# A change to a kernel

A Trainium2 kernel in raw Bass. Each change is traced through the code before it is run; then its result is given, and at the end why.

## The inputs

From the reference program:

~~~python
kernel_name = 'mk_audio_tower_d1_tok_audfeat1024_r4_1b0c00'
~~~

The reference program's inputs, by name, type and shape:

~~~text
x: float32 [16, 375, 256]
L0_tok_W: float32 [256, 768]
L0_tok_b: float32 [256]
L0_attn_Wi: float32 [768, 256]
L0_attn_conv_w: float32 [384, 1, 4]
L0_attn_conv_b: float32 [384]
L0_attn_Wg: float32 [768, 384]
L0_attn_bg: float32 [768]
L0_attn_forget_base: float32 [384]
L0_attn_Wo: float32 [256, 384]
L0_ffn_w1: float32 [1024, 256]
L0_ffn_b1: float32 [1024]
L0_ffn_w2: float32 [256, 1024]
L0_ffn_b2: float32 [256]
~~~

## The kernel

This version passes the check below. Parts that the changes do not touch are left out, as marked.

~~~python
from contextlib import ExitStack
import concourse.bass as bass
from concourse import mybir
ALU = mybir.AluOpType
ACT = mybir.ActivationFunctionType
F32 = mybir.dt.float32
F32R = mybir.dt.float32r
P = 128
NSEQ = 16
T_IN = 375
DIM = 256
SHIFTS = (0, 3, 6)
T = T_IN - SHIFTS[-1]
TP = T + 1
TT = 123
NT = T // TT
KX = DIM // P
HID = 384
KH = HID // P
FF = 1024
KF = FF // P
PART = ((0, 6), (6, 8))
LAST_PART = ((0, 3), (3, 6), (6, 8))
TAPS = 4
NJ = len(SHIFTS) * KX
LN_EPS = 1e-5
BETA_EPS = 1e-6
GATE_C = -8.0
S_CONVW, S_CONVB, S_BG, S_BASE, S_B1 = 0, 12, 15, 21, 24
S_COLS = 32
SP_STEPS = 20
BANK_FG = (7, 0, 1, 5, 6, 4)
BANK_FG_FIRST = (5, 6, 7, 0, 1, 4)
BANK_T2 = (2, 3)
BANK_TOK = (7, 0, 1)
BANK_E = (5, 6, 4, 2, 3, 1, 5, 6)
BANK_T1 = (7, 0)
BANK_T1_FIRST = (5, 6)
BANK_T1_SECOND = (2, 3)
BANK_ALPHA = (2, 3)
BANK_E_NEXT_LAST = (7, 0, 1, 2, 3, 5, 6, 4)
BANK_ATT_LAST = (7, 0, 1)
BANK_T2_LAST = (7, 0)
BANK_E_LAST = (6, 4, 1, 2, 3, 5, 6, 4)
BANK_FFN_LAST = {-2: (2, 3, 5), -1: (7, 0, 1)}
BANK_U = (7, 0, 1)
BANK_GATE = (2, 3, 4)
GATE_ORDER = (2, 0, 1)
BANK_ATT = (5, 6, 4)
BANK_FFN = 2
def need(eng, sem, value):
    if isinstance(value, int) and value <= 0:
        return
    eng.wait_ge(sem, value)
def parts(n):
    return LAST_PART if at(n, NSEQ - 1) else PART
def fg_banks(n):
    return BANK_FG_FIRST if at(n, 0) or at(n, 1) else BANK_FG
def e_banks(n):
    return BANK_E_NEXT_LAST if at(n, NSEQ - 2) else BANK_E_LAST if at(n, NSEQ - 1) else BANK_E
def at(i, k):
    return isinstance(i, int) and i == k
def tower(nc, xT, wtokT, wiT, wgT, woT, w1T, w2T, params, rows, out):
    with ExitStack() as ctx:
        def sb(name, shape, dt=F32):
            return ctx.enter_context(nc.sbuf_tensor(name, shape, dt))
        def sem(name):
            return ctx.enter_context(nc.semaphore(name))
        ps = ctx.enter_context(nc.psum_tensor("ps", [P, 8, 512], F32))
        tok_wh, tok_wl = sb("tok_wh", [P, NJ, DIM], F32R), sb("tok_wl", [P, NJ, DIM], F32R)
        wi_h, wi_l = sb("wi_h", [P, KX, 2 * HID], F32R), sb("wi_l", [P, KX, 2 * HID], F32R)
# ... lines 72 to 75 left out
        stage_a, stage_b = sb("stage_a", [P, 2048]), sb("stage_b", [P, 2048])
        par = sb("par", [P, S_COLS])
        row = sb("row", [P, 2, DIM])
        alpha1 = sb("alpha1", [P, KF])
        alpha2 = sb("alpha2", [P, DIM])
        half_bg = sb("half_bg", [P, 2 * KH])
        decay_c = sb("decay_c", [P, KH])
        sp = sb("sp", [P, 6, KH])
        ident = sb("ident", [P, P])
        ones = sb("ones", [P, P])
        mhalf = sb("mhalf", [P, NT])
        ln_bias = sb("ln_bias", [P, 1])
        tok_raw = stage_a[:, 0:NJ * DIM].rearrange("p (j o) -> p j o", j=NJ)
        x_raw = sb("x_raw", [P, 2, KX, T_IN])
        x_h, x_l = sb("x_h", [P, KX, T_IN], F32R), sb("x_l", [P, KX, T_IN], F32R)
# ... lines 91 to 101 left out
        uc = sb("uc", [P, KH, T])
# ... lines 103 to 108 left out
        state = sb("state", [P, KH, T])
# ... lines 110 to 112 left out
        g_h, g_l = sb("g_h", [P, KF, T], F32R), sb("g_l", [P, KF, T], F32R)
# ... lines 114 to 117 left out
        out_stored = [sem("out_stored0"), sem("out_stored1")]
        consts_ready, ident_zero, ident_ready, pads_ready = (
            sem("consts_ready"), sem("ident_zero"), sem("ident_ready"), sem("pads_ready"))
        w_hi, w_lo, wg_lo = sem("w_hi"), sem("w_lo"), sem("wg_lo")
        sp_step, sp_exp = sem("sp_step"), sem("sp_exp")
        sign_part, signs_ready, w2_step = sem("sign_part"), sem("signs_ready"), sem("w2_step")
        folded = sem("folded")
        abs_ready, alpha_sum, alpha_ready = sem("abs_ready"), sem("alpha_sum"), sem("alpha_ready")
        x_hi, x_split = sem("x_hi"), sem("x_split")
        tok_done, h_ready = sem("tok_done"), sem("h_ready")
        bn_ready = [sem("bn_ready1"), sem("bn_ready2")]
        sums_ready, terms_ready = [sem("sums1"), sem("sums2")], [sem("terms1"), sem("terms2")]
        veps_ready, rstd_ready = [sem("veps1"), sem("veps2")], [sem("rstd1"), sem("rstd2")]
# ... lines 131 to 134 left out
        fg_done, tanh_ready = sem("fg_done"), sem("tanh_ready")
        decay_ready, sq_ready, ln_ready, beta_ready = (
            sem("decay_ready"), sem("sq_ready"), sem("ln_ready"), sem("beta_ready"))
        v_ready, xt_ready, scanned, y_ready, y_hi, y_lo = (
            sem("v_ready"), sem("xt_ready"), sem("scanned"), sem("y_ready"), sem("y_hi"), sem("y_lo"))
        att_done, h2_ready = sem("att_done"), sem("h2_ready")
        xn2_ready, t2_done, xb_hi, xb_lo = sem("xn2_ready"), sem("t2_done"), sem("xb_hi"), sem("xb_lo")
        ff1_done, g_ready, g_hi, g_lo = sem("ff1_done"), sem("g_ready"), sem("g_hi"), sem("g_lo")
        ffn_done, ffn_scaled, outb_ready, out_ready = (
            sem("ffn_done"), sem("ffn_scaled"), sem("outb_ready"), sem("out_ready"))
        def raw(a):
            return a.bitcast(F32)
# ... lines 147 to 154 left out
        def ffn_tile(n, t):
            if at(n, NSEQ - 2) or at(n, NSEQ - 1):
                return ps[0:TT, BANK_FFN_LAST[n - NSEQ][t], 0:DIM]
            return ps[0:TT, BANK_FFN:BANK_FFN + 2].rearrange("p b n -> p (b n)")[:, t * DIM:(t + 1) * DIM]
        def exists(i):
            return not isinstance(i, int) or 0 <= i < NSEQ
        block = ctx.enter_context(nc.Block())
        @block.sync
        def _(sp_eng):
            def load(n, p):
                need(sp_eng, x_split, n - 1)
                sp_eng.dma_start(x_raw[:, p], xT[n]).then_inc(in_x[p], 16)
            def store(n, p):
                need(sp_eng, out_ready, n + 1)
                sp_eng.dma_start(out[n], outb[0:TT, p]).then_inc(out_stored[p], 16)
            def store_tiles(n, p):
                for t in range(NT):
                    sp_eng.wait_ge(out_ready, n + 1 + t)
                    sp_eng.dma_start(out[n][:, t], outb[0:TT, p, t]).then_inc(out_stored[p], 16)
            load(0, 0)
            for k in (0, 1):
                cols = slice(k * NJ // 2 * DIM, (k + 1) * NJ // 2 * DIM)
                sp_eng.dma_start(stage_a[:, cols], wtokT[:, cols]).then_inc(in_tok[k], 16)
            sp_eng.dma_start(stage_b[:, 0:KX * 2 * HID], wiT).then_inc(in_wi, 16)
            load(1, 1)
            sp_eng.dma_start(stage_c[:, :], wgT).then_inc(in_wg, 16)
            sp_eng.wait_ge(w_hi, 2)
            sp_eng.wait_ge(w_lo, 2)
            sp_eng.dma_start(stage_a[:, :], w1T).then_inc(in_w1, 16)
            sp_eng.wait_ge(w_hi, 4)
            sp_eng.wait_ge(w_lo, 3)
            sp_eng.dma_start(stage_b[:, :], w2T).then_inc(in_w2, 16)
            sp_eng.wait_ge(wg_lo, KH)
            sp_eng.dma_start(stage_c[:, 0:KH * DIM], woT).then_inc(in_wo, 16)
            def body(i, p):
                if exists(i + 2):
                    load(i + 2, p)
                if exists(i - 1):
                    store(i - 1, 1 - p)
            steps(sp_eng, body)
            store_tiles(NSEQ - 1, (NSEQ - 1) % 2)
            sp_eng.wait_ge(out_stored[0], 16 * (NSEQ // 2))
            sp_eng.wait_ge(out_stored[1], 16 * (NSEQ // 2 - 1 + NT))
        @block.gpsimd
        def _(pool):
# ... lines 200 to 209 left out
            def split_x(n, p):
                pool.wait_ge(x_hi, n + 1)
                hi, lo = (x1_h, x1_l) if at(n, 1) else (x_h[:, :, :], x_l[:, :, :])
                pool.tensor_tensor(lo, x_raw[:, p], raw(hi), ALU.subtract).then_inc(x_split, 1)
            def rsqrt(n, which):
                pool.wait_ge(veps_ready[which], n + 1)
                pool.tensor_tensor(rstd[which][0:TT, :], var_eps[which][0:TT, :], mhalf[0:TT, :],
                                   ALU.pow).then_inc(rstd_ready[which], 1)
            def residual(n, p):
                rsqrt(n, 1)
                if not at(n, 0) and not at(n, 1):
                    pool.wait_ge(out_stored[p], 8 * (n - p))
                for t in range(NT):
                    ins = pool.tensor_tensor(outb[0:TT, p, t], h[0:TT, p, t], row[0:TT, 1], ALU.add)
                ins.then_inc(outb_ready, 1)
            def w2_signs():
                flat_sign = w2_sign[:, :, :].rearrange("p a b -> p (a b)")
                positive = g_h[:, :, :].rearrange("p a b -> p (a b)")[:, 0:KF * DIM]
                pool.wait_ge(in_w2, 16)
                pool.tensor_scalar(flat_sign, stage_b[:, :], 0.0, None, ALU.is_lt).then_inc(w2_step, 1)
                pool.tensor_scalar(positive, stage_b[:, :], 0.0, None, ALU.is_gt).then_inc(w2_step, 1)
                pool.wait_ge(w2_step, 2)
                pool.tensor_tensor(flat_sign, raw(positive), raw(flat_sign), ALU.subtract).then_inc(w2_step, 1)
                pool.wait_ge(w2_step, 3)
                pool.tensor_tensor(stage_b[:, :], stage_b[:, :], raw(flat_sign), ALU.mult).then_inc(w2_step, 1)
                pool.wait_ge(w2_step, 4)
            def fold_w2():
# ... lines 237 to 242 left out
            def fold_w1():
                pool.wait_ge(abs_ready, 1)
                pool.tensor_tensor(stage_a[:, 0:FF], stage_a[:, 0:FF], stage_a[:, FF:2 * FF],
                                   ALU.add).then_inc(folded, 1)
# ... lines 247 to 257 left out
            def finish(n, p):
                pool.wait_ge(outb_ready, n + 1)
                pool.wait_ge(ffn_scaled, n + 1)
                pool.tensor_tensor(outb[0:TT, p], outb[0:TT, p], ffn_s[0:TT], ALU.add).then_inc(out_ready, 1)
            def wg_low(k):
                pool.wait_ge(w_hi, 4)
                pool.tensor_tensor(wg_l[:, k], stage_c[:, k * 2 * HID:(k + 1) * 2 * HID], raw(wg_h[:, k]),
                                   ALU.subtract).then_inc(wg_lo, 1)
            split_x(0, 0)
            split_x(1, 1)
            wg_low(0)
            rsqrt(0, 0)
            wg_low(1)
            wg_low(2)
            pool.wait_ge(tok_done, 6)
            for padded in (u_h, u_l):
                pool.memset(raw(padded[:, :, T:TP]), 0.0).then_inc(pads_ready, 1)
            rsqrt(1, 0)
# ... lines 276 to 281 left out
        def _(act):
# ... lines 283 to 286 left out
            def hi_part(dst, src, arrived):
                act.wait_ge(arrived, 16)
                act.activation(dst, src, ACT.Copy).then_inc(w_hi, 1)
            def w1_magnitudes():
                act.wait_ge(signs_ready, 1)
                act.activation(stage_a[:, :], stage_a[:, :], ACT.Abs).then_inc(abs_ready, 1)
            def x_part(n, p):
                act.wait_ge(in_x[p], 8 * (n - p) + 16)
                if not at(n, 1):
                    need(act, tok_done, 3 * n)
                dst = x1_h if at(n, 1) else x_h[:, :, :]
                act.activation(dst, x_raw[:, p], ACT.Copy).then_inc(x_hi, 1)
# ... lines 299 to 311 left out
            def last_tap(n, chunks=range(KH)):
                for c in chunks:
                    act.wait_ge(gi_done, 6 * n + c + 1)
                    if c == 0:
                        need(act, v_ready, n)
                        need(act, u_lo, 3 * n)
                    act.activation(uc[:, c], ps[:, BANK_U[c], 0:T], ACT.Identity,
                                   scale=par[:, S_CONVW + TAPS * c + 3:S_CONVW + TAPS * c + 4],
                                   bias=par[:, S_CONVB + c:S_CONVB + c + 1]).then_inc(tap0_ready, 1)
            def gate_gelu(n, p, chunks=GATE_ORDER):
                act.wait_ge(gi_done, 6 * n + 2 * KH)
                need(act, y_ready, n - 1)
                for c in chunks:
                    act.activation(gate[:, p, c], ps[:, BANK_GATE[c], 0:T], ACT.Gelu).then_inc(gate_ready, 1)
            def u_parts(n, chunks=range(KH)):
                need(act, fg_done, 6 * n)
                for c in chunks:
                    act.wait_ge(taps, 9 * n + 3 * (c + 1) if at(n, 0) or at(n, 1) else 9 * n + 6 + c + 1)
                    act.activation(u_h[:, c, 0:T], uc[:, c], ACT.Copy).then_inc(u_hi, 1)
            def gates_tanh(n, ms=range(2 * KH)):
                for m in ms:
                    act.wait_ge(fg_done, 6 * n + m + 1)
                    if m == 0:
                        need(act, scanned, 3 * n)
                    if m == KH:
                        need(act, y_lo, n)
                    dst = decay[:, m] if m < KH else state[:, m - KH]
                    act.activation(dst, ps[:, fg_banks(n)[m], 0:T], ACT.Tanh, scale=0.5,
                                   bias=half_bg[:, m:m + 1]).then_inc(tanh_ready, 1)
            def xb_parts(n, banks=BANK_T2):
                for c in range(KX):
                    act.wait_ge(t2_done, 2 * n + c + 1)
                    if c == 0:
                        need(act, ff1_done, 8 * n)
                    act.activation(xb_h[:, c, 0:T], ps[:, banks[c], 0:T], ACT.Copy).then_inc(xb_hi, 1)
            def decays(n):
                act.preload_act_table_set("natural_log_exp_and_others")
                for c in range(KH):
                    if at(n, 0):
                        last_tap(1, [c])
                    act.wait_ge(tanh_ready, 6 * n + c + 1)
                    act.activation(decay[:, c], decay[:, c], ACT.Exp, scale=decay_c[:, c:c + 1],
                                   bias=decay_c[:, c:c + 1]).then_inc(decay_ready, 1)
                if at(n, 0):
                    u_parts(1, range(0, 2))
                if at(n, NSEQ - 1):
                    xb_parts(n - 1)
                else:
                    act.wait_ge(decay_ready, 3 * n + 3)
                    need(act, xt_ready, n)
                    act.activation(beta[:, :, :], decay[:, :, :], ACT.Square).then_inc(sq_ready, 1)
                if at(n, 0):
                    u_parts(1, range(2, 3))
                act.wait_ge(sq_ready, n + 1)
                act.activation(beta[:, :, :], beta[:, :, :], ACT.Ln, scale=-0.25,
                               bias=ln_bias[:, 0:1]).then_inc(ln_ready, 1)
                act.wait_ge(ln_ready, n + 1)
                act.activation(beta[:, :, :], beta[:, :, :], ACT.Exp, scale=0.5).then_inc(beta_ready, 1)
            def ffn_gelu(n, half, chunks=None):
                for c in chunks or range(*parts(n)[half]):
                    act.wait_ge(ff1_done, 8 * n + c + 1)
                    if c == parts(n)[half][0]:
                        need(act, g_lo, 2 * n if at(n, NSEQ - 1) else 2 * n - 1 + half)
                    act.activation(g[:, c], ps[:, e_banks(n)[c], 0:T], ACT.Gelu, scale=alpha1[:, c:c + 1],
                                   bias=par[:, S_B1 + c:S_B1 + c + 1]).then_inc(g_ready, 1)
            def ffn_hi(n, half):
                a, b = parts(n)[half]
                act.wait_ge(g_ready, 8 * n + b)
                need(act, ffn_done, n)
                act.activation(g_h[:, a:b], g[:, a:b],
                               ACT.Copy).then_inc(g_hi, 1)
            def y_part_chunk(n, c):
                act.wait_ge(y_ready, n + 1 + c)
                if c == 0:
                    act.wait_ge(att_done, 3 * n)
                act.activation(y_h[:, c], state[:, c], ACT.Copy).then_inc(y_hi, 1)
            def y_part(n):
                act.wait_ge(y_ready, n + 1)
                need(act, att_done, 3 * n)
                act.activation(y_h[:, :, :], state[:, :, :], ACT.Copy).then_inc(y_hi, 1)
# ... lines 392 to 397 left out
            def first(i, p):
                gates_tanh(0, range(KH))
                xa_parts(1, BANK_T1_SECOND)
                w1_magnitudes()
                gates_tanh(0, range(KH, 2 * KH))
                act.wait_ge(sp_step, SP_STEPS)
                decays(0)
                gate_gelu(1, 1)
                y_part(0)
                x_part(2, 0)
            def last(i, p):
                n = NSEQ - 1
                gates_tanh(n, range(KH))
                decays(n)
                act.preload_act_table_set("gelu_and_others")
                gates_tanh(n, range(KH, 2 * KH))
                ffn_gelu(n - 1, 0, range(0, 3))
                y_part_chunk(n, 0)
                ffn_gelu(n - 1, 0, range(3, 4))
                y_part_chunk(n, 1)
                ffn_gelu(n - 1, 0, range(4, 6))
                y_part_chunk(n, 2)
# ... lines 420 to 422 left out
            def body(i, p):
# ... lines 424 to 438 left out
                ffn_gelu(i - 1, 0, range(3, 6))
                ffn_gelu(i - 1, 1)
                y_part(i)
                ffn_hi(i - 1, 0)
                gate_gelu(i + 1, 1 - p, GATE_ORDER[:1])
                last_tap(i + 1)
                ffn_hi(i - 1, 1)
                gate_gelu(i + 1, 1 - p, GATE_ORDER[1:])
                if exists(i + 2):
                    x_part(i + 2, p)
                u_parts(i + 1)
            steps(act, body)
            n = NSEQ - 1
            xb_parts(n, BANK_T2_LAST)
            for part in range(len(parts(n))):
                ffn_gelu(n, part)
                ffn_hi(n, part)
        @block.vector
        def _(dve):
            step = [0]
            def sp_op(ins):
                step[0] += 1
                ins.then_inc(sp_step, 1)
                dve.wait_ge(sp_step, step[0])
            dve.wait_ge(in_par, 16)
            base = par[:, S_BASE:S_BASE + KH]
            sp_op(dve.tensor_scalar(sp[:, 0], base, -1.0, None, ALU.mult))
            sp_op(dve.tensor_tensor(sp[:, 1], base, sp[:, 0], ALU.max))
            sp_op(dve.tensor_scalar(half_bg[:, :], par[:, S_BG:S_BG + 2 * KH], 0.5, None, ALU.mult))
            def softplus():
                dve.wait_ge(sp_exp, 1)
                sp_op(dve.tensor_scalar(sp[:, 3], sp[:, 2], 2.0, None, ALU.add))
                sp_op(dve.reciprocal(sp[:, 4], sp[:, 3]))
                sp_op(dve.tensor_tensor(sp[:, 2], sp[:, 2], sp[:, 4], ALU.mult))
                sp_op(dve.tensor_tensor(sp[:, 3], sp[:, 2], sp[:, 2], ALU.mult))
                last = 9
                for k in range(last, 0, -1):
                    src = sp[:, 4] if k < last else sp[:, 5]
                    if k == last:
                        ins = dve.memset(sp[:, 5], 0.0)
                        ins.then_inc(sp_step, 1)
                        step[0] += 1
                        dve.wait_ge(sp_step, step[0])
                    sp_op(dve.scalar_tensor_tensor(out=sp[:, 4], in0=src, scalar=1.0 / (2 * k + 1), in1=sp[:, 3],
                                                   op0=ALU.add, op1=ALU.mult))
                sp_op(dve.scalar_tensor_tensor(out=sp[:, 4], in0=sp[:, 4], scalar=1.0, in1=sp[:, 2],
                                               op0=ALU.add, op1=ALU.mult))
                sp_op(dve.tensor_scalar(sp[:, 0], base, 0.0, 0.5 * GATE_C, ALU.max, ALU.mult))
                sp_op(dve.scalar_tensor_tensor(out=decay_c[:, :], in0=sp[:, 4], scalar=GATE_C, in1=sp[:, 0],
                                               op0=ALU.mult, op1=ALU.add))
                assert step[0] == SP_STEPS
            def lo_part(k, dst, src, hi):
                dve.wait_ge(w_hi, k)
                dve.tensor_tensor(dst, src, raw(hi), ALU.subtract).then_inc(w_lo, 1)
            def flat(a):
                return a[:, :, :].rearrange("p a b -> p (a b)")
            for k in (0, 1):
                js = slice(k * NJ // 2, (k + 1) * NJ // 2)
                lo_part(k + 1, tok_wl[:, js], tok_raw[:, js], tok_wh[:, js])
            lo_part(3, flat(wi_l), stage_b[:, 0:KX * 2 * HID], flat(wi_h))
            def w1_signs():
                dve.wait_ge(in_w1, 16)
                dve.tensor_scalar(flat(w1_sign), stage_a[:, :], 0.0, None, ALU.is_lt).then_inc(sign_part, 1)
                dve.wait_ge(sign_part, 1)
                dve.scalar_tensor_tensor(out=flat(w1_sign), in0=stage_a[:, :], scalar=0.0, in1=raw(flat(w1_sign)),
                                         op0=ALU.is_gt, op1=ALU.subtract).then_inc(signs_ready, 1)
            def add_tok(n, p):
                for t in range(NT):
                    dve.wait_ge(tok_done, 3 * n + t + 1)
                    if t == 0:
                        need(dve, outb_ready, n - 1)
                    dve.tensor_tensor(h[0:TT, p, t], ps[0:TT, BANK_TOK[t], 0:DIM], row[0:TT, 0],
                                      ALU.add).then_inc(h_ready, 1)
                    dve.wait_ge(h_ready, 3 * n + t + 1)
                    dve.bn_stats(stats[0][0:TT, t], h[0:TT, p, t]).then_inc(bn_ready[0], 1)
            def moments(n, which):
                st, mo = stats[which][0:TT], moment[which]
                dve.wait_ge(bn_ready[which], 3 * n + 3)
                dve.tensor_tensor(mo[0:TT, :, 0:2], st[:, :, 1:3], st[:, :, 4:6], ALU.add).then_inc(sums_ready[which], 1)
                dve.tensor_tensor(mo[0:TT, :, 2], st[:, :, 1], st[:, :, 4], ALU.subtract).then_inc(sums_ready[which], 1)
                dve.wait_ge(sums_ready[which], 2 * n + 2)
                dve.tensor_scalar(mo[0:TT, :, 3], mo[0:TT, :, 1], 1.0 / DIM, LN_EPS, ALU.mult,
                                  ALU.add).then_inc(terms_ready[which], 1)
                dve.scalar_tensor_tensor(out=mo[0:TT, :, 4], in0=mo[0:TT, :, 2], scalar=0.25, in1=mo[0:TT, :, 2],
                                         op0=ALU.mult, op1=ALU.mult).then_inc(terms_ready[which], 1)
                dve.tensor_scalar(mean[which][0:TT, :], mo[0:TT, :, 0], 0.5, None, ALU.mult).then_inc(
                    terms_ready[which], 1)
                dve.wait_ge(terms_ready[which], 3 * n + 3)
                dve.tensor_tensor(var_eps[which][0:TT, :], mo[0:TT, :, 3], mo[0:TT, :, 4], ALU.add).then_inc(
                    veps_ready[which], 1)
            def norm(n, p, which, xn, ready, transposed):
                dve.wait_ge(rstd_ready[which], n + 1)
                need(dve, transposed, 2 * n)
                for t in range(NT):
                    dve.tensor_scalar(xn[0:TT, t], h[0:TT, p, t], mean[which][0:TT, t:t + 1],
                                      rstd[which][0:TT, t:t + 1], ALU.subtract, ALU.mult).then_inc(ready, 1)
            def xa_low(n, banks):
                for c in range(KX):
                    dve.wait_ge(xa_hi, 2 * n + c + 1)
                    dve.tensor_tensor(xa_l[:, c, 0:T], ps[:, banks[c], 0:T], raw(xa_h[:, c, 0:T]),
                                      ALU.subtract).then_inc(xa_lo, 1)
# ... lines 540 to 547 left out
            def tap(c, d):
                w = S_CONVW + TAPS * c + 3 - d
                dve.scalar_tensor_tensor(out=uc[:, c, d:T], in0=ps[:, BANK_U[c], 0:T - d],
                                         scalar=par[:, w:w + 1], in1=uc[:, c, d:T],
                                         op0=ALU.mult, op1=ALU.add).then_inc(taps, 1)
# ... lines 553 to 563 left out
            def u_low(n, chunks=range(KH)):
                for c in chunks:
                    dve.wait_ge(u_hi, 3 * n + c + 1)
                    dve.tensor_tensor(u_l[:, c, 0:T], uc[:, c], raw(u_h[:, c, 0:T]), ALU.subtract).then_inc(u_lo, 1)
            def input_term(n):
                dve.wait_ge(tanh_ready, 6 * n + 6)
                dve.scalar_tensor_tensor(out=state[:, :, :], in0=state[:, :, :], scalar=1.0, in1=uc[:, :, :],
                                         op0=ALU.add, op1=ALU.mult).then_inc(v_ready, 1)
            def xb_low(n, banks=BANK_T2):
                for c in range(KX):
                    dve.wait_ge(xb_hi, 2 * n + c + 1)
                    dve.tensor_tensor(xb_l[:, c, 0:T], ps[:, banks[c], 0:T], raw(xb_h[:, c, 0:T]),
                                      ALU.subtract).then_inc(xb_lo, 1)
# ... lines 577 to 583 left out
            def recur(n, chunks=range(KH)):
                dve.wait_ge(xt_ready, n + 1)
                for c in chunks:
                    dve.tensor_tensor_scan(state[:, c], decay[:, c], state[:, c], 0.0, ALU.mult,
                                           ALU.add).then_inc(scanned, 1)
            def gated(n, p):
                dve.wait_ge(scanned, 3 * n + 3)
                dve.wait_ge(gate_ready, 3 * n + 3)
                dve.tensor_tensor(state[:, :, :], state[:, :, :], gate[:, p], ALU.mult).then_inc(y_ready, 1)
            def y_low(n):
                dve.wait_ge(y_hi, n + 1)
                dve.tensor_tensor(y_l[:, :, :], state[:, :, :], raw(y_h[:, :, :]), ALU.subtract).then_inc(y_lo, 1)
            def ffn_low(n, half):
                a, b = parts(n)[half]
                dve.wait_ge(g_hi, 2 * n + half + 1)
                dve.tensor_tensor(g_l[:, a:b], g[:, a:b], raw(g_h[:, a:b]), ALU.subtract).then_inc(g_lo, 1)
            def add_att(n, p):
                banks = BANK_ATT_LAST if at(n, NSEQ - 1) else BANK_ATT
                for t in range(NT):
                    dve.wait_ge(att_done, 3 * n + t + 1)
                    dve.tensor_tensor(h[0:TT, p, t], h[0:TT, p, t], ps[0:TT, banks[t], 0:DIM],
                                      ALU.add).then_inc(h2_ready, 1)
                for t in range(NT):
                    dve.wait_ge(h2_ready, 3 * n + t + 1)
                    dve.bn_stats(stats[1][0:TT, t], h[0:TT, p, t]).then_inc(bn_ready[1], 1)
                moments(n, 1)
            def scale_ffn(n):
                dve.wait_ge(ffn_done, n + 1)
                need(dve, out_ready, n)
                for t in range(NT):
                    ins = dve.tensor_tensor(ffn_s[0:TT, t], ffn_tile(n, t), alpha2[0:TT, :], ALU.mult)
                ins.then_inc(ffn_scaled, 1)
            dve.wait_ge(in_row, 16)
            add_tok(0, 0)
            moments(0, 0)
            norm(0, 0, 0, xn1, xn1_ready, t1_done)
            add_tok(1, 1)
            xa_low(0, BANK_T1_FIRST)
            moments(1, 0)
            conv_by_chunk(0)
            norm(1, 1, 0, xn1, xn1_ready, t1_done)
            w1_signs()
            xa_low(1, BANK_T1_SECOND)
            softplus()
            lo_part(5, flat(wo_l), stage_c[:, 0:KH * DIM], flat(wo_h))
            def first(i, p):
                input_term(0)
                conv_by_chunk(1)
                scale_input(0)
                recur(0)
                gated(0, 0)
                y_low(0)
                dve.wait_ge(alpha_sum, 1)
                dve.tensor_scalar(alpha1[:, :], ps[:, BANK_ALPHA[0], 0:2 * KF:2], 1.0 / DIM, None,
                                  ALU.mult).then_inc(alpha_ready, 1)
                dve.wait_ge(alpha_sum, 2)
                dve.tensor_scalar(alpha2[:, :], ps[:, BANK_ALPHA[1], 0:DIM], 1.0 / FF, None,
                                  ALU.mult).then_inc(alpha_ready, 1)
            def last(i, p):
                n = NSEQ - 1
                for c in range(KH):
                    dve.wait_ge(decay_ready, 3 * n + c + 1)
                    ins = dve.tensor_tensor(beta[:, c], decay[:, c], decay[:, c], ALU.mult)
                ins.then_inc(sq_ready, 1)
                xb_low(n - 1)
                def input_chunk(c):
                    dve.wait_ge(tanh_ready, 6 * n + KH + c + 1)
                    dve.scalar_tensor_tensor(out=state[:, c], in0=state[:, c], scalar=1.0, in1=uc[:, c],
                                             op0=ALU.add, op1=ALU.mult).then_inc(v_ready, 1)
                def scale_chunk(c):
                    if c == 0:
                        dve.wait_ge(beta_ready, n + 1)
                    dve.wait_ge(v_ready, n + 1 + c)
                    dve.tensor_tensor(state[:, c], state[:, c], beta[:, c], ALU.mult).then_inc(xt_ready, 1)
                def scan_chunk(c):
                    dve.wait_ge(xt_ready, n + 1 + c)
                    dve.tensor_tensor_scan(state[:, c], decay[:, c], state[:, c], 0.0, ALU.mult,
                                           ALU.add).then_inc(scanned, 1)
                def gated_chunk(c):
                    dve.wait_ge(scanned, 3 * n + 1 + c)
                    if c == 0:
                        dve.wait_ge(gate_ready, 3 * n + 3)
                    dve.tensor_tensor(state[:, c], state[:, c], gate[:, p, c], ALU.mult).then_inc(y_ready, 1)
                def low_chunk(c):
                    dve.wait_ge(y_hi, n + 1 + c)
                    dve.tensor_tensor(y_l[:, c], state[:, c], raw(y_h[:, c]), ALU.subtract).then_inc(y_lo, 1)
                input_chunk(0)
                input_chunk(1)
                scale_chunk(0)
                scale_chunk(1)
                scan_chunk(0)
                input_chunk(2)
                gated_chunk(0)
                scan_chunk(1)
                scale_chunk(2)
                gated_chunk(1)
                scan_chunk(2)
                low_chunk(0)
                gated_chunk(2)
                low_chunk(1)
                low_chunk(2)
                ffn_low(n - 1, 0)
                add_att(n, p)
# ... lines 687 to 720 left out
                scale_ffn(i - 1)
            steps(dve, body)
            n = NSEQ - 1
            p = n % 2
            xb_low(n, BANK_T2_LAST)
            for part in range(len(parts(n))):
                ffn_low(n, part)
            dve.wait_ge(outb_ready, n + 1)
            dve.wait_ge(out_ready, n)
            for t in range(NT):
                dve.wait_ge(ffn_done, n + 1 + t)
                dve.tensor_tensor(ffn_s[0:TT, t], ffn_tile(n, t), alpha2[0:TT, :],
                                  ALU.mult).then_inc(ffn_scaled, 1)
                dve.wait_ge(ffn_scaled, n + 1 + t)
                dve.tensor_tensor(outb[0:TT, p, t], outb[0:TT, p, t], ffn_s[0:TT, t], ALU.add).then_inc(out_ready, 1)
        @block.tensor
        def _(pe):
            def split_product(acc, pairs, first=True, last=True):
                for k, (a, b) in enumerate(pairs):
                    ins = pe.matmul(acc, a, b, start=(first and k == 0), stop=(last and k == len(pairs) - 1))
                return ins
            def A(n):
                pe.wait_ge(x_split, n + 1)
                xs = (x1_h, x1_l) if at(n, 1) else (x_h, x_l)
                for t in range(NT):
                    if at(n, 1):
                        pe.wait_ge(h_ready, t + 1)
                    else:
                        need(pe, tanh_ready, 6 * (n - 1) + t + (3 if at(n, 2) else 1))
                    for j in range(NJ):
                        if at(n, 0) and t == 0 and j % (NJ // 2) == 0:
                            pe.wait_ge(w_lo, 1 + 2 * j // NJ)
                        f0 = t * TT + SHIFTS[j // KX]
                        xh, xl = (x[:, j % KX, f0:f0 + TT] for x in xs)
                        ins = split_product(ps[0:TT, BANK_TOK[t], 0:DIM],
                                            [(xh, tok_wh[:, j]), (xh, tok_wl[:, j]), (xl, tok_wh[:, j])],
                                            j == 0, j == NJ - 1)
                    ins.then_inc(tok_done, 1)
            def transposes(n, xn, ready, banks, done):
                for t in range(NT):
                    pe.wait_ge(ready, 3 * n + t + 1)
                    for c in range(KX):
                        ins = pe.transpose(ps[:, banks[c], t * TT:(t + 1) * TT], xn[0:TT, t, c * P:(c + 1) * P],
                                           ident[0:TT, 0:TT])
                        if t == NT - 1:
                            ins.then_inc(done, 1)
# ... lines 767 to 784 left out
            def gate_part(n, m, k):
                wh, wl = wg_h[:, k, m * P:(m + 1) * P], wg_l[:, k, m * P:(m + 1) * P]
                return split_product(ps[:, fg_banks(n)[m], 0:TP], [(wh, u_h[:, k]), (wl, u_h[:, k]), (wh, u_l[:, k])],
                                     k == 0, k == KH - 1)
            def C_forget(n):
                if at(n, 0) or at(n, 1):
                    for k in range(KH):
                        pe.wait_ge(u_lo, 3 * n + k + 1)
                        for m in range(KH):
                            if k == KH - 1:
                                gate_part(n, m, k).then_inc(fg_done, 1)
                            else:
                                gate_part(n, m, k)
                    return
                for m in range(KH):
                    for k in range(KH):
                        if m == 0:
                            pe.wait_ge(u_lo, 3 * n + k + 1)
                        ins = gate_part(n, m, k)
                    ins.then_inc(fg_done, 1)
            def C_input(n):
                for m in range(KH, 2 * KH):
                    if at(n, 0) or at(n, 1):
                        if m == 2 * KH - 1:
                            pe.wait_ge(gate_ready, 3 * n + 1)
                    else:
                        pe.wait_ge(h2_ready, 3 * (n - 1) + (m - KH) + 1)
                    for k in range(KH):
                        ins = gate_part(n, m, k)
                    ins.then_inc(fg_done, 1)
            def D(n, prev):
                banks = BANK_ATT_LAST if at(n, NSEQ - 1) else BANK_ATT
                for t in range(NT):
                    if at(n, 0):
                        pe.wait_ge(tanh_ready, 6 + (1, 2, 6)[t])
                    elif at(n, NSEQ - 1):
                        pe.wait_ge(g_ready, 8 * prev + t + 1)
                    elif t < 2:
                        pe.wait_ge(g_ready, 8 * prev + 7 + t)
                    else:
                        pe.wait_ge(gate_ready, 3 * (n + 1) + 1)
                    for k in range(KH):
                        if t == 0 and (k == 0 or at(n, NSEQ - 1)):
                            pe.wait_ge(y_lo, n + 1 + k)
                        yh, yl = (y[:, k, t * TT:(t + 1) * TT] for y in (y_h, y_l))
                        ins = split_product(ps[0:TT, banks[t], 0:DIM],
                                            [(yh, wo_h[:, k]), (yh, wo_l[:, k]), (yl, wo_h[:, k])],
                                            k == 0, k == KH - 1)
                    ins.then_inc(att_done, 1)
            def E(n, half):
                for c in range(*parts(n)[half]):
                    if at(n, NSEQ - 2):
                        held = {0: 1, 1: 2, 2: 3, 5: 4, 6: 5, 7: 6}
                        if c in held:
                            pe.wait_ge(tanh_ready, 6 * (n + 1) + held[c])
                    elif c < 3 and exists(n + 1):
                        pe.wait_ge(tanh_ready, 6 * (n + 1) + 4 + c)
                    if at(n, NSEQ - 1) and c == 3:
                        pe.wait_ge(ffn_scaled, n)
                    if c == 5 and exists(n + 2):
                        pe.wait_ge(h_ready, 3 * (n + 2) + 3)
                    if c >= 6 and not at(n, NSEQ - 2):
                        pe.wait_ge(g_ready, 8 * n + c - 5)
                    for k in range(KX):
                        if c == 0:
                            pe.wait_ge(xb_lo, 2 * n + k + 1)
                        w = w1_sign[:, k, c * P:(c + 1) * P]
                        ins = split_product(ps[:, e_banks(n)[c], 0:TP], [(w, xb_h[:, k]), (w, xb_l[:, k])],
                                            k == 0, k == KX - 1)
                    ins.then_inc(ff1_done, 1)
            def ffn_pairs(t, a, b):
                return [(gp[:, c, t * TT:(t + 1) * TT], w2_sign[:, c]) for c in range(a, b) for gp in (g_h, g_l)]
            def F(n):
                if exists(n + 2):
                    pe.wait_ge(gate_ready, 3 * (n + 2) + 3)
                for t in range(NT):
                    for k, (a, b) in enumerate(parts(n)):
                        if t == 0:
                            pe.wait_ge(g_lo, 2 * n + k + 1)
                        ins = split_product(ffn_tile(n, t), ffn_pairs(t, a, b), a == 0, b == KF)
                ins.then_inc(ffn_done, 1)
            def F_last(n):
                for k, (a, b) in enumerate(parts(n)):
                    pe.wait_ge(g_lo, 2 * n + k + 1)
                    for t in range(NT):
                        if at(n, NSEQ - 2) and k == 0 and t == 2:
                            pe.wait_ge(g_ready, 8 * n + 6)
                        ins = split_product(ffn_tile(n, t), ffn_pairs(t, a, b), a == 0, b == KF)
                        if b == KF and (t == NT - 1 or at(n, NSEQ - 1)):
                            ins.then_inc(ffn_done, 1)
            A(0)
            A(1)
            pe.wait_ge(ident_ready, 1)
            transposes(0, xn1, xn1_ready, BANK_T1_FIRST, t1_done)
            pe.wait_ge(w_lo, 3)
            pe.wait_ge(pads_ready, 4)
            B(0, -1)
            pe.wait_ge(wg_lo, KH)
            pe.wait_ge(pads_ready, 6)
            def body(i, p):
# ... lines 885 to 887 left out
                    transposes(1, xn1, xn1_ready, BANK_T1_SECOND, t1_done)
                    C_input(0)
                    B(1, -1)
                    return
                if at(i, NSEQ - 1):
                    C_forget(i)
                    pe.wait_ge(ffn_scaled, i - 1)
                    transposes(i - 1, xn2, xn2_ready, BANK_T2, t2_done)
                    C_input(i)
                    E(i - 1, 0)
                    E(i - 1, 1)
                    D(i, i - 1)
                    F_last(i - 1)
                    return
                C_forget(i)
# ... lines 903 to 934 left out
def chunked(a, k):
    import numpy as np
    return np.ascontiguousarray(a.reshape(k, P, a.shape[1]).transpose(1, 0, 2).reshape(P, k * a.shape[1]))
def kernel(x, L0_tok_W, L0_tok_b, L0_attn_Wi, L0_attn_conv_w, L0_attn_conv_b, L0_attn_Wg, L0_attn_bg,
# ... lines 939 to 942 left out
    def cols(v):
        return np.asarray(v).reshape(-1, P).T
# ... lines 945 to 958 left out
    args = [nc.dram_tensor(name, a.shape, F32, kind="ExternalInput").ap() for name, a in arrays.items()]
    out = nc.dram_tensor("out", (NSEQ, T, DIM), F32, kind="ExternalOutput").ap()
# ... lines 961 to 964 left out
~~~

## The check

Each version is built for the chip and then run in the instruction-level simulator with its race detector on. The run must end, and the outputs must be finite and agree with the reference within bounds. A version can fail by a data race, a semaphore race, a deadlock, NaN or inf, wrong values, a read of memory that it has not written, or a refusal by the build. The simulator fills memory that was never written with NaN and refuses most reads of bytes that still belong to an earlier tile. The race detector takes semaphore waits and drains, with what follows from them, as order. Queue order serves between TensorE's matmuls and transposes, except in the row-tile case below; on another engine it does not order a compute instruction's write after an earlier compute instruction's read, whatever the distance. It also counts as data races, when nothing orders them, two engines on one PSUM bank and 32-partition quadrant, reads included; two matmuls from different row tiles of one tiling mode into one bank and quadrant; and two Pool instructions in which different Q7 cores both read or both write the same 16 partitions, the cores being counted from each operand's start partition. A wait on an engine's compute instruction covers its earlier compute instructions. Most reads of SBUF or PSUM bytes last written under another tensor's name are refused, padding included.

## Change 1, to the kernel above

~~~diff
--- before.py
+++ after.py
@@ -20,7 +20,7 @@
 FF = 1024
 KF = FF // P
 PART = ((0, 6), (6, 8))
-LAST_PART = ((0, 3), (3, 6), (6, 8))
+LAST_PART = ((0, 2), (2, 4), (4, 6), (6, 8))
 TAPS = 4
 NJ = len(SHIFTS) * KX
 LN_EPS = 1e-5
@@ -28,7 +28,7 @@
 GATE_C = -8.0
 S_CONVW, S_CONVB, S_BG, S_BASE, S_B1 = 0, 12, 15, 21, 24
 S_COLS = 32
-SP_STEPS = 20
+SP_STEPS = 21
 BANK_FG = (7, 0, 1, 5, 6, 4)
 BANK_FG_FIRST = (5, 6, 7, 0, 1, 4)
 BANK_T2 = (2, 3)
@@ -79,6 +79,7 @@
         alpha1 = sb("alpha1", [P, KF])
         alpha2 = sb("alpha2", [P, DIM])
         half_bg = sb("half_bg", [P, 2 * KH])
+        minus_bg = sb("minus_bg", [P, 2 * KH])
         decay_c = sb("decay_c", [P, KH])
         sp = sb("sp", [P, 6, KH])
         ident = sb("ident", [P, P])
@@ -121,6 +122,8 @@
         w_hi, w_lo, wg_lo = sem("w_hi"), sem("w_lo"), sem("wg_lo")
         sp_step, sp_exp = sem("sp_step"), sem("sp_exp")
         sign_part, signs_ready, w2_step = sem("sign_part"), sem("signs_ready"), sem("w2_step")
+        g_hi_last = sem("g_hi_last")
+        last_step = sem("last_step")
         folded = sem("folded")
         abs_ready, alpha_sum, alpha_ready = sem("abs_ready"), sem("alpha_sum"), sem("alpha_ready")
         x_hi, x_split = sem("x_hi"), sem("x_split")
@@ -175,8 +178,8 @@
             for k in (0, 1):
                 cols = slice(k * NJ // 2 * DIM, (k + 1) * NJ // 2 * DIM)
                 sp_eng.dma_start(stage_a[:, cols], wtokT[:, cols]).then_inc(in_tok[k], 16)
+            load(1, 1)
             sp_eng.dma_start(stage_b[:, 0:KX * 2 * HID], wiT).then_inc(in_wi, 16)
-            load(1, 1)
             sp_eng.dma_start(stage_c[:, :], wgT).then_inc(in_wg, 16)
             sp_eng.wait_ge(w_hi, 2)
             sp_eng.wait_ge(w_lo, 2)
@@ -216,12 +219,17 @@
                 pool.tensor_tensor(rstd[which][0:TT, :], var_eps[which][0:TT, :], mhalf[0:TT, :],
                                    ALU.pow).then_inc(rstd_ready[which], 1)
             def residual(n, p):
-                rsqrt(n, 1)
+                if at(n, 0):
+                    pool.wait_ge(h2_ready, NT)
+                else:
+                    rsqrt(n, 1)
                 if not at(n, 0) and not at(n, 1):
                     pool.wait_ge(out_stored[p], 8 * (n - p))
                 for t in range(NT):
                     ins = pool.tensor_tensor(outb[0:TT, p, t], h[0:TT, p, t], row[0:TT, 1], ALU.add)
                 ins.then_inc(outb_ready, 1)
+                if at(n, 0):
+                    rsqrt(0, 1)
             def w2_signs():
                 flat_sign = w2_sign[:, :, :].rearrange("p a b -> p (a b)")
                 positive = g_h[:, :, :].rearrange("p a b -> p (a b)")[:, 0:KF * DIM]
@@ -265,8 +273,8 @@
                                    ALU.subtract).then_inc(wg_lo, 1)
             split_x(0, 0)
             split_x(1, 1)
+            rsqrt(0, 0)
             wg_low(0)
-            rsqrt(0, 0)
             wg_low(1)
             wg_low(2)
             pool.wait_ge(tok_done, 6)
@@ -355,7 +363,14 @@
                 if at(n, 0):
                     u_parts(1, range(0, 2))
                 if at(n, NSEQ - 1):
-                    xb_parts(n - 1)
+                    for m in range(KH, 2 * KH):
+                        act.wait_ge(fg_done, 6 * n + m + 1)
+                        if m == KH:
+                            act.wait_ge(y_lo, n)
+                        act.activation(state[:, m - KH], ps[:, BANK_FG[m], 0:T], ACT.Exp, scale=-1.0,
+                                       bias=minus_bg[:, m:m + 1]).then_inc(tanh_ready, 1)
+                        if m == KH:
+                            xb_parts(n - 1)
                 else:
                     act.wait_ge(decay_ready, 3 * n + 3)
                     need(act, xt_ready, n)
@@ -409,8 +424,6 @@
                 n = NSEQ - 1
                 gates_tanh(n, range(KH))
                 decays(n)
-                act.preload_act_table_set("gelu_and_others")
-                gates_tanh(n, range(KH, 2 * KH))
                 ffn_gelu(n - 1, 0, range(0, 3))
                 y_part_chunk(n, 0)
                 ffn_gelu(n - 1, 0, range(3, 4))
@@ -442,8 +455,8 @@
                 ffn_hi(i - 1, 0)
                 gate_gelu(i + 1, 1 - p, GATE_ORDER[:1])
                 last_tap(i + 1)
+                gate_gelu(i + 1, 1 - p, GATE_ORDER[1:])
                 ffn_hi(i - 1, 1)
-                gate_gelu(i + 1, 1 - p, GATE_ORDER[1:])
                 if exists(i + 2):
                     x_part(i + 2, p)
                 u_parts(i + 1)
@@ -452,7 +465,8 @@
             xb_parts(n, BANK_T2_LAST)
             for part in range(len(parts(n))):
                 ffn_gelu(n, part)
-                ffn_hi(n, part)
+                if part in (0, 3):
+                    ffn_hi(n, part)
         @block.vector
         def _(dve):
             step = [0]
@@ -465,6 +479,7 @@
             sp_op(dve.tensor_scalar(sp[:, 0], base, -1.0, None, ALU.mult))
             sp_op(dve.tensor_tensor(sp[:, 1], base, sp[:, 0], ALU.max))
             sp_op(dve.tensor_scalar(half_bg[:, :], par[:, S_BG:S_BG + 2 * KH], 0.5, None, ALU.mult))
+            sp_op(dve.tensor_scalar(minus_bg[:, :], par[:, S_BG:S_BG + 2 * KH], -1.0, None, ALU.mult))
             def softplus():
                 dve.wait_ge(sp_exp, 1)
                 sp_op(dve.tensor_scalar(sp[:, 3], sp[:, 2], 2.0, None, ALU.add))
@@ -495,7 +510,6 @@
             for k in (0, 1):
                 js = slice(k * NJ // 2, (k + 1) * NJ // 2)
                 lo_part(k + 1, tok_wl[:, js], tok_raw[:, js], tok_wh[:, js])
-            lo_part(3, flat(wi_l), stage_b[:, 0:KX * 2 * HID], flat(wi_h))
             def w1_signs():
                 dve.wait_ge(in_w1, 16)
                 dve.tensor_scalar(flat(w1_sign), stage_a[:, :], 0.0, None, ALU.is_lt).then_inc(sign_part, 1)
@@ -595,7 +609,10 @@
                 dve.tensor_tensor(y_l[:, :, :], state[:, :, :], raw(y_h[:, :, :]), ALU.subtract).then_inc(y_lo, 1)
             def ffn_low(n, half):
                 a, b = parts(n)[half]
-                dve.wait_ge(g_hi, 2 * n + half + 1)
+                if at(n, NSEQ - 1) and half in (1, 2):
+                    dve.wait_ge(g_hi_last, half)
+                else:
+                    dve.wait_ge(g_hi, 2 * n + (2 if half == 3 else half + 1))
                 dve.tensor_tensor(g_l[:, a:b], g[:, a:b], raw(g_h[:, a:b]), ALU.subtract).then_inc(g_lo, 1)
             def add_att(n, p):
                 banks = BANK_ATT_LAST if at(n, NSEQ - 1) else BANK_ATT
@@ -613,9 +630,11 @@
                 for t in range(NT):
                     ins = dve.tensor_tensor(ffn_s[0:TT, t], ffn_tile(n, t), alpha2[0:TT, :], ALU.mult)
                 ins.then_inc(ffn_scaled, 1)
+            softplus()
             dve.wait_ge(in_row, 16)
             add_tok(0, 0)
             moments(0, 0)
+            lo_part(3, flat(wi_l), stage_b[:, 0:KX * 2 * HID], flat(wi_h))
             norm(0, 0, 0, xn1, xn1_ready, t1_done)
             add_tok(1, 1)
             xa_low(0, BANK_T1_FIRST)
@@ -624,7 +643,6 @@
             norm(1, 1, 0, xn1, xn1_ready, t1_done)
             w1_signs()
             xa_low(1, BANK_T1_SECOND)
-            softplus()
             lo_part(5, flat(wo_l), stage_c[:, 0:KH * DIM], flat(wo_h))
             def first(i, p):
                 input_term(0)
@@ -648,8 +666,12 @@
                 xb_low(n - 1)
                 def input_chunk(c):
                     dve.wait_ge(tanh_ready, 6 * n + KH + c + 1)
-                    dve.scalar_tensor_tensor(out=state[:, c], in0=state[:, c], scalar=1.0, in1=uc[:, c],
-                                             op0=ALU.add, op1=ALU.mult).then_inc(v_ready, 1)
+                    dve.tensor_scalar(state[:, c], state[:, c], 1.0, None, ALU.add).then_inc(last_step, 1)
+                    dve.wait_ge(last_step, 2 * c + 1)
+                    dve.reciprocal(state[:, c], state[:, c]).then_inc(last_step, 1)
+                    dve.wait_ge(last_step, 2 * c + 2)
+                    dve.scalar_tensor_tensor(out=state[:, c], in0=state[:, c], scalar=2.0, in1=uc[:, c],
+                                             op0=ALU.mult, op1=ALU.mult).then_inc(v_ready, 1)
                 def scale_chunk(c):
                     if c == 0:
                         dve.wait_ge(beta_ready, n + 1)
@@ -669,15 +691,15 @@
                     dve.tensor_tensor(y_l[:, c], state[:, c], raw(y_h[:, c]), ALU.subtract).then_inc(y_lo, 1)
                 input_chunk(0)
                 input_chunk(1)
+                input_chunk(2)
                 scale_chunk(0)
                 scale_chunk(1)
                 scan_chunk(0)
-                input_chunk(2)
+                scale_chunk(2)
                 gated_chunk(0)
                 scan_chunk(1)
-                scale_chunk(2)
+                scan_chunk(2)
                 gated_chunk(1)
-                scan_chunk(2)
                 low_chunk(0)
                 gated_chunk(2)
                 low_chunk(1)
@@ -724,6 +746,11 @@
             p = n % 2
             xb_low(n, BANK_T2_LAST)
             for part in range(len(parts(n))):
+                if part in (1, 2):
+                    a, b = parts(n)[part]
+                    dve.wait_ge(g_ready, 8 * n + b)
+                    dve.wait_ge(ffn_done, n)
+                    dve.tensor_copy(g_h[:, a:b], g[:, a:b]).then_inc(g_hi_last, 1)
                 ffn_low(n, part)
             dve.wait_ge(outb_ready, n + 1)
             dve.wait_ge(out_ready, n)
@@ -739,7 +766,34 @@
                 for k, (a, b) in enumerate(pairs):
                     ins = pe.matmul(acc, a, b, start=(first and k == 0), stop=(last and k == len(pairs) - 1))
                 return ins
+            def A_first():
+                def add(t, j, which):
+                    f0 = t * TT + SHIFTS[j // KX]
+                    xh, xl = (x[:, j % KX, f0:f0 + TT] for x in (x_h, x_l))
+                    pairs = [(xh, tok_wh[:, j]), (xh, tok_wl[:, j]), (xl, tok_wh[:, j])]
+                    return split_product(ps[0:TT, BANK_TOK[t], 0:DIM], [pairs[w] for w in which],
+                                         j == 0 and 0 in which, j == NJ - 1 and 2 in which)
+                pe.wait_ge(x_hi, 1)
+                pe.wait_ge(w_hi, 1)
+                for t in range(NT):
+                    for j in range(NJ // 2):
+                        add(t, j, (0,))
+                pe.wait_ge(w_lo, 1)
+                for t in range(NT):
+                    for j in range(NJ // 2):
+                        add(t, j, (1,))
+                pe.wait_ge(x_split, 1)
+                for t in range(NT):
+                    for j in range(NJ // 2):
+                        add(t, j, (2,))
+                pe.wait_ge(w_lo, 2)
+                for t in range(NT):
+                    for j in range(NJ // 2, NJ):
+                        ins = add(t, j, (0, 1, 2))
+                    ins.then_inc(tok_done, 1)
             def A(n):
+                if at(n, 0):
+                    return A_first()
                 pe.wait_ge(x_split, n + 1)
                 xs = (x1_h, x1_l) if at(n, 1) else (x_h, x_l)
                 for t in range(NT):
@@ -748,8 +802,6 @@
                     else:
                         need(pe, tanh_ready, 6 * (n - 1) + t + (3 if at(n, 2) else 1))
                     for j in range(NJ):
-                        if at(n, 0) and t == 0 and j % (NJ // 2) == 0:
-                            pe.wait_ge(w_lo, 1 + 2 * j // NJ)
                         f0 = t * TT + SHIFTS[j // KX]
                         xh, xl = (x[:, j % KX, f0:f0 + TT] for x in xs)
                         ins = split_product(ps[0:TT, BANK_TOK[t], 0:DIM],
@@ -802,8 +854,8 @@
                             pe.wait_ge(u_lo, 3 * n + k + 1)
                         ins = gate_part(n, m, k)
                     ins.then_inc(fg_done, 1)
-            def C_input(n):
-                for m in range(KH, 2 * KH):
+            def C_input(n, ms=range(KH, 2 * KH)):
+                for m in ms:
                     if at(n, 0) or at(n, 1):
                         if m == 2 * KH - 1:
                             pe.wait_ge(gate_ready, 3 * n + 1)
@@ -857,18 +909,17 @@
             def F(n):
                 if exists(n + 2):
                     pe.wait_ge(gate_ready, 3 * (n + 2) + 3)
-                for t in range(NT):
-                    for k, (a, b) in enumerate(parts(n)):
-                        if t == 0:
-                            pe.wait_ge(g_lo, 2 * n + k + 1)
-                        ins = split_product(ffn_tile(n, t), ffn_pairs(t, a, b), a == 0, b == KF)
-                ins.then_inc(ffn_done, 1)
+                for k, (a, b) in enumerate(parts(n)):
+                    pe.wait_ge(g_lo, 2 * n + k + 1)
+                    for t in (0, 2):
+                        split_product(ffn_tile(n, t), ffn_pairs(t, a, b), a == 0, b == KF)
+                split_product(ffn_tile(n, 1), ffn_pairs(1, 0, KF)).then_inc(ffn_done, 1)
             def F_last(n):
                 for k, (a, b) in enumerate(parts(n)):
                     pe.wait_ge(g_lo, 2 * n + k + 1)
                     for t in range(NT):
-                        if at(n, NSEQ - 2) and k == 0 and t == 2:
-                            pe.wait_ge(g_ready, 8 * n + 6)
+                        if k == 0 and t == 2:
+                            pe.wait_ge(g_ready, 8 * n + (6 if at(n, NSEQ - 2) else 3))
                         ins = split_product(ffn_tile(n, t), ffn_pairs(t, a, b), a == 0, b == KF)
                         if b == KF and (t == NT - 1 or at(n, NSEQ - 1)):
                             ins.then_inc(ffn_done, 1)
@@ -891,9 +942,10 @@
                     return
                 if at(i, NSEQ - 1):
                     C_forget(i)
+                    C_input(i, [KH])
                     pe.wait_ge(ffn_scaled, i - 1)
                     transposes(i - 1, xn2, xn2_ready, BANK_T2, t2_done)
-                    C_input(i)
+                    C_input(i, [KH + 1, KH + 2])
                     E(i - 1, 0)
                     E(i - 1, 1)
                     D(i, i - 1)
~~~

### Trace

1. Hunks in order:
 - `LAST_PART` goes to four pairs; `SP_STEPS` 21; new buffer `minus_bg`; new semaphores `g_hi_last`, `last_step`.
 - Sync queue: `load(1, 1)` before the `wiT` load.
 - Pool: `residual(0)` waits `h2_ready` and runs `rsqrt(0, 1)` last; `rsqrt(0, 0)` before `wg_low(0)`.
 - ACT: `decays(15)` takes the input gate as Exp from banks 5, 6, 4 into `state`; the late tanh and a table preload go; second gates before `ffn_hi(i - 1, 1)`; tail `ffn_hi` only for parts 0 and 3.
 - DVE: the `minus_bg` step, `softplus()` earlier, `lo_part(3)` later, new `ffn_low` waits, `input_chunk` with reciprocal, chunk order, tail `tensor_copy` into `g_h`.
 - PE: `A_first` (banks 7, 0, 1), `C_input` with `ms`, `F` reordered (banks 2, 3), `F_last` wait, `last` order.

2. `SP_STEPS`. Steps before softplus: 3 plus `minus_bg` = 4. Softplus: add, reciprocal, two mults (4), memset (1), nine loop steps, then three: 17. Sum 21, so the assert and `act.wait_ge(sp_step, SP_STEPS)` agree. That wait in `first` also precedes the only read of `minus_bg`, at n=15.

3. Does early `softplus()` stall? It waits `sp_exp` 1. Its ACT producer is in left-out lines; it needs `sp[:, 1]`, which DVE writes at its start. The softplus now precedes `add_tok(0)`, so a producer queued behind ACT work on `xn1` would make a cycle. The printed lines show no such placement; the point stays open and unguessed. Inside, each step waits its own `sp_step` count, so reuse of `sp[:, 0]` is ordered.

4. `lo_part(3)` is after `moments(0, 0)`. `add_tok(0)` needs `tok_done` 1 to 3; `A_first` needs only `w_lo` 2, from the earlier loop. `w_lo` keeps its order 1, 2, 3; the `w2T` load and `B(0)` wait 3. Pool's `rsqrt(0, 0)` needs `veps_ready`, from the same `moments`, before any `wg_lo`; nothing on that path waits `wg_lo`. The moved `load(1, 1)` has `need(..., 0)`, no wait.

5. `A_first`: NJ=6. Pass one, j=0..2, product 0: `start` at j=0 of each t. The three groups lie in banks 7, 0, 1, so one `first_mm` does not clear another's bits (the Trainium skill, PSUM, clears one bank × quadrants). Product 1 after `w_lo` 1, product 2 after `x_split` 1, both with start False; j=3..5 all three products after `w_lo` 2, which follows `w_hi` 2. `stop` comes at j=5. Each j gets its three products once, and `tok_done` rises once per t to 3. `x_h` is covered by `x_hi` 1.

6. `residual(0)`: is `h` final, and may `add_tok(2)` overwrite it? `h2_ready` 3 comes after all three adds of `add_att(0)`. `outb_ready` no longer implies `bn_stats` of n=0, but DVE itself runs `dve.wait_ge(bn_ready[which], 3 * n + 3)` in `moments(0, 1)`, so its later write is ordered. `rsqrt(0, 1)` waits `veps_ready[1]` 1, which does not depend on Pool work behind it; no cycle.

7. ACT body: second gates before `ffn_hi(i - 1, 1)`. `F(n)` already waits `gate_ready` 3(n+2)+3 before any matmul, and the matmuls that raise `gi_done` do not sit behind that F. All `ffn_gelu(i - 1, ...)` are issued earlier, so `g_ready` waits are fed. `B`'s own lines are left out. Here PE's reads of `g_h` are ordered by `g_lo` and DVE's by `g_hi`, not by `gate_ready`; order lost there costs nothing.

8. `F`: tile 0 is bank 2 columns 0–255, tile 1 bank 2 columns 256–511, tile 2 bank 3. Interleaving 0 and 2 uses two banks. Tile 1 begins after tile 0 is complete, and its `first_mm` clears bits, not data. Bank 3 is now written after `g_lo` 2n+1 only: its earlier user is E chunk 4, and part 0 is (0, 6), so `ffn_hi` waited `g_ready` 8n+6. Gate chunk 1 in bank 3 is covered by `gate_ready`. `ffn_done` still rises once.

9. `decays(15)`. m=3: `fg_done` 94 from `C_input(15, [3])`, which waits `h2_ready` 43 from body 14. `y_lo` 15 orders the write of `state` after `y_low(14)` and, through `y_hi`, ACT's own read. Then `xb_parts(14)` needs the transposes, which PE issues next; then m=4, 5 follow `C_input(i, [KH + 1, KH + 2])`. PE waits `ffn_scaled` 14, given by `scale_ffn(13)` in body 14. DVE: `sq_ready`, then `xb_low(14)` on `xb_hi`, then inputs. ACT's Ln waits `sq_ready` 16, issued by DVE before it waits on anything of that Ln. No cycle.

10. Banks there: transposes in 2, 3; gates in 5, 6, 4; E(14) chunks 5, 6, 7 take 5, 6, 4 and wait `tanh_ready` 94, 95, 96, which the Exps now raise in the same order. Chunks 3, 4 reuse 2, 3 after `xb_lo` 30.

11. Arithmetic: Exp gives e = exp(-(x+b)); DVE forms 2·(1/(1+e))·uc. Before: (tanh((x+b)/2)+1)·uc, the same number. `last_step` waits 2c+1, 2c+2 match increments 1..6 and separate the in-place steps. Overflow would need x+b below about -88. Without the preload, Gelu follows the log/exp set; `first` already runs `decays(0)` then `gate_gelu(1, 1)` with no printed preload between.

12. DVE chunk order: scale 0, 1 (`v_ready` 16, 17), scan 0 (`xt_ready` 16), scale 2, gated 0 (`scanned` 46), scans 1, 2 (`xt_ready` 17, 18), gated 1, low 0 (`y_hi` 16). ACT issues that y chunk after gelu chunks 0–2 of n=14, which need E(14) and `tanh_ready` up to 93. Counts agree and each precedes its wait.

13. Tail, n=15. `g_hi`: part 0 gives 31, part 3 gives 32; `ffn_low` waits 31, `g_hi_last` 1, 2, then 32. `g_lo` becomes 31..34, matching `2 * n + k + 1`. The copy waits `g_ready` 124 or 126 and `ffn_done` 15 (F(14) complete), so no old `g_h` reader remains. DVE writes to F32R tensors occur elsewhere (`lo_part`, `w1_sign`), so operand and type are legal. `g_l = g - g_h` then corrects the copy's rounding.

14. Does tile 2 of `F_last(15)` meet E chunk 2 in bank 1? Part 0 ends at chunk 1, so `g_lo` 31 proves only `g_ready` 122. The added `pe.wait_ge(g_ready, 8 * n + ... 3)` = 123 closes it. Tiles 7 and 0 held the transposed data, read before `xb_lo`. ACT's chunk 2 gelu waits only `ff1_done` and `g_lo` 30, so the wait is met. PE's loop over E parts of n=15 is left out; ACT and DVE use `range(len(parts(n)))`.

15. Weighing: no printed line yields a fault. The riskiest new access is the bank 1 write in `F_last(15)`, closed by the `g_ready` 123 wait. The remaining risks are the unseen `sp_exp` producer, the unseen E calls and the rounding of the DVE copy. The forecast is a pass.

Verdict before the run: it passes the check (chance of passing: 77 in 100).

### Result

The version passed the check.

## Why change 1 passed

A near version failed with a data race:

~~~text
PsumBankConflict: PSUM bank conflict (core 0): PE WRITE(ps) and the earlier Activation READ(ps) both use PSUM bank 1, partitions 0-31, and nothing orders them: the earlier instruction is Activation instruction #596 and engine PE is only synchronized with Activation instructions through #595.
Prior Instruction I-939 : ACT Activation wait:S[g_lo]>=30 out=[dt.float32@g_set+738:[[2952, 128], [1, 369]]] in=[dt.float32@ps_set+512:[[4096, 128], [1, 369]], dt.float32@par_set+26:[[32, 128], [1, 1]], dt.float32@alpha1_set+2:[[8, 128], [1, 1]], 0] func=ActivationFunctionType.Gelu  update:S[g_ready]++1
[cut]
~~~

From that version to this one:

~~~diff
--- before.py
+++ after.py
@@ -919,6 +919,6 @@
                     pe.wait_ge(g_lo, 2 * n + k + 1)
                     for t in range(NT):
-                        if at(n, NSEQ - 2) and k == 0 and t == 2:
-                            pe.wait_ge(g_ready, 8 * n + 6)
+                        if k == 0 and t == 2:
+                            pe.wait_ge(g_ready, 8 * n + (6 if at(n, NSEQ - 2) else 3))
                         ins = split_product(ffn_tile(n, t), ffn_pairs(t, a, b), a == 0, b == KF)
                         if b == KF and (t == NT - 1 or at(n, NSEQ - 1)):
~~~

The weakest place is PSUM bank 1 in the last sequence. `BANK_E_LAST[2]` is 1, so the Gelu of chunk 2 reads it; `BANK_FFN_LAST[-1]` is `(7, 0, 1)`, so tile 2 of `F_last(15)` writes it.

In the kernel before the change, part 0 was `(0, 3)`. Its `ffn_hi` waited `g_ready` 8·15+3 = 123, so PE's wait on `g_lo` 31 covered chunk 2. With `(0, 2)` that chain reaches only `g_ready` 122.

In `F_last`, the near version waited on `g_ready` only under `at(n, NSEQ - 2)`. Its message fits chunk 2: `ps_set+512` is bank 1, `alpha1_set+2` and `par_set+26` are index 2, and the wait is `g_lo` 30. PE was synchronized through Activation #595, likely `ffn_hi(15, 0)`, one instruction before the Gelu, #596. The message names PE's write only as `ps`; that it is tile 2's matmul is likely.

This version waits `8 * n + (6 if at(n, NSEQ - 2) else 3)`, which is 123 for n=15. The deciding rule, two engines on one bank and quadrant need order, stands in the message and in the Trainium skill's PSUM page.

The trace in hindsight. The forecast was right. Step 14 decided it: part 0 now ends at chunk 1, `g_lo` 31 proves `g_ready` 122, and the added wait for 123 covers the bank 1 read. The near version's message confirms the Gelu's read of bank 1 against a PE write there, and the added wait stands directly before tile 2's matmul.

No step's argument is false; in step 14 "Tiles 7 and 0" should read banks 7 and 0, those of `BANK_T2_LAST`.

Step 3 left the `sp_exp` producer open, and step 14 the PE loop over the parts of n=15; both lie in left-out lines. Step 7 left `B` unseen, and step 11 relied on no printed preload. The pass settles these for the simulator: no deadlock, race or wrong value came of them. Behaviour on a chip is not run.

To carry over. When a first part is made smaller, recount which chunks its semaphore chain still proves read, and check every PSUM bank that a later matmul reuses on the strength of that chain.
